# A change to a kernel

A Trainium2 kernel in raw Bass. Each change is traced through the code before it is run; then its result is given, and at the end why.

## The inputs

From the reference program:

~~~python
kernel_name = 'mk_decoder_postln_d1_seqx_r8_0944d7'
~~~

The reference program's inputs, by name, type and shape:

~~~text
x: float32 [4, 256, 256]
ctx_1024: float32 [4, 256, 128]
L0_attn_wq: float32 [256, 256]
L0_attn_bq: float32 [256]
L0_attn_wk: float32 [256, 256]
L0_attn_bk: float32 [256]
L0_attn_wv: float32 [256, 256]
L0_attn_bv: float32 [256]
L0_attn_wg: float32 [256, 256]
L0_attn_bg: float32 [256]
L0_attn_wo: float32 [256, 256]
L0_attn_bo: float32 [256]
L0_attn_gn_w: float32 [256]
L0_attn_gn_b: float32 [256]
L0_attn_gamma: float32 [16]
L0_xattn_in_proj_w: float32 [256, 128]
L0_xattn_conv_w: float32 [256, 4]
L0_xattn_conv_b: float32 [256]
L0_xattn_x_proj_w: float32 [40, 256]
L0_xattn_dt_proj_w: float32 [256, 8]
L0_xattn_dt_proj_b: float32 [256]
L0_xattn_A_log: float32 [256, 16]
L0_xattn_D: float32 [256]
L0_ffn_Wg: float32 [8, 256]
L0_ffn_W1: float32 [896, 256]
L0_ffn_W2: float32 [256, 896]
L0_ffn_W3: float32 [896, 256]
L0_ffn_A1: float32 [8, 32, 256]
L0_ffn_B1: float32 [8, 896, 32]
L0_ffn_A2: float32 [8, 32, 896]
L0_ffn_B2: float32 [8, 256, 32]
L0_ffn_A3: float32 [8, 32, 256]
L0_ffn_B3: float32 [8, 896, 32]
~~~

## The kernel

This version passes the check below. Parts that the changes do not touch are left out, as marked.

~~~python
import concourse.bass as bass
from concourse import mybir
from contextlib import ExitStack
B, S, H = 4, 256, 256
P = 128
NT, NH2 = S // P, H // P
HEADS, DH = 16, 16
GH = P // DH
DI, DS, DR, DC = 256, 16, 8, 4
E, R, F = 8, 32, 896
FM = F // P
EPS = 1e-5
NR = 2 * E + 2
UN = 2
UNITS = 2 * DS // UN
RING = 4
SKEW = 16
MASKS = 16 * (P // SKEW + 2)
CONSTS = 18 + E
VEC = {}
_at = 0
for _n, _w in (("bq", 2), ("bk", 2), ("bg", 2), ("gnw", 2), ("gnb", 2), ("cw", 2 * DC), ("cb", 2),
               ("dtb", 2), ("D", 2), ("alog", 2 * DS)):
    VEC[_n] = (_at, _at + _w)
    _at += _w
NVEC = _at
FFW = {}
_at = 0
for _n, _w in (("A1", 2 * 256), ("A3", 2 * 256), ("A2", FM * 256), ("W2", FM * H), ("B2", 2 * H)):
    FFW[_n] = (_at, _at + _w)
    _at += _w
NFFW = _at
SPLIT = ("W1", "W3", "B1", "B3")
BLOCK = F // 2
BLOCKS = len(SPLIT) * 2 * F // BLOCK
PER_W = 2 * F // BLOCK
FF_PIECES = [("W1",), ("W3",), ("B3",), ("A1", "A3"), ("A2",), ("W2",), ("B2",)]
PER = dict(
    x_in=16, xn_in=16, ctx_in=16, bc_out=16, b_in0=64, b_in1=64, c_in0=64, c_in1=64, y_out=16,
    gen_filled=21,
    conv_in=3, conv_step=6, conv_tanh=1, u_ready=1, dbl_ready=1, dt_parts=4, dt_exp=1, dt_log=1, dt_step=4,
# ... lines 42 to 48 stand in the diff
    xl_ready=1, am_ready=4, amh_ready=4, aml_ready=2, aml_pool=2,
    th_ready=14, s_ready=14, q3_ready=14, xs_ready=7, xsum_ready=7, xs_used=14,
    a2_ready=3, down_done=1, r3_ready=8, r3_pow=1, y_ready=2,
)
GIVEN = ("xs_used", "xsum_ready", "r3_ready", "a2_ready", "xs_ready", "s_ready", "q3_ready", "y_out")
READ = dict(IN=("conv_in", 3), Q=("q_ready", 2), K=("k_ready", 2), V=("v_ready", 4), DBL=("dbl_ready", 1),
            KN=("kd_ready", 1), DT=("dt_parts", 4), GATE=("gate_lin", 2), KV=("kv_ready", 1))
FIRST = ("IN", "Q", "DBL", "DT", "K", "V", "KN", "GATE", "KV")
LATER = ("IN", "Q", "DBL", "DT", "K", "V", "KN", "GATE", "KV")
GEN_END = [("sc_ready", i + 1) for i in range(8)] + [("gn_step", 6), ("gn_step", 9), ("r1_ready", 1), ("zT_ready", 1)]
G_SC = len(LATER)
(G_MEAN, G_VAR, G_OUT, G_Z) = range(G_SC + 8, G_SC + 12)
def order(b):
    return FIRST if b == 0 else LATER
MAIN = [(0, 0), (1, 0), (0, 1), (1, 1), (2, 0), (3, 0), (2, 1), (3, 1), (4, 0), (5, 0), (4, 1), (5, 1), (6, 0), (6, 1)]
XF = [("xl_ready", 1), ("lg_ready", 1), ("rtT_ready", 1), ("mk_ready", 1), ("mk_ready", 2), ("rw_ready", 1)] + [("q3_ready", n + 1) for n in range(len(MAIN))]
X_X2, X_LG, X_RT, X_MK, X_MD, X_RW, X_MAIN = range(7)
XF_BANK = [1, 0, 2, 0, 2, 0] + [(m + 1) % 2 for m, _ in MAIN]
XF_BANK_LAST = [1, 0, 2, 0, 2, 2] + [(m + 1) % 2 for m, _ in MAIN]
def xf_bank(fb, i):
    return (XF_BANK_LAST if fb == B - 1 else XF_BANK)[i]
HIGH_DVE = {1: (1, 0), 2: (1, 1), 3: (1, 2), 4: (1, 3)}
HIGH_ACT = {5: (3, 0), 6: (3, 1), 7: (3, 2), 8: (3, 3), 9: (2, 0), 10: (2, 1), 11: (2, 2), 12: (2, 3)}
LOW_POOL = {0: (0, 2), 1: (0, 3), 2: (1, 0), 3: (1, 1), 4: (1, 2), 5: (1, 3),
            8: (3, 0), 9: (3, 1), 10: (3, 2), 11: (3, 3), 12: (2, 0)}
HIGH_SEM = {0: ("dve_high", 0), 1: ("dve_high", PER_W), 2: ("act_high", PER_W), 3: ("act_high", 0)}
SCANS = [[0], [1], [2], [3, 4], [5], [6], [7], [8, 9], [10], [11, 12], [13, 14], [15], [], []]
SUMS = [[], [0], [1], [2], [3], [4, 5], [6], [7], [8], [9, 10], [11], [12], [13, 14], [15]]
DOWNS = {9: (0,), 10: (1, 2), 11: (3,), 12: (4,)}
DOWNS_LAST = {9: (0,), 10: (1,), 11: (2,)}
def downs(nb):
    return DOWNS if nb is not None else DOWNS_LAST
# ... lines 81 to 88 left out
def decoder_layer(nc, x, xT, ctxT, vec, rows, gamma, wattn, wssm, wdt, wroute, wff, wsp, out):
# ... lines 90 to 94 left out
    with ExitStack() as ctx:
        def sb(name, *shape, dtype=f32):
            return ctx.enter_context(nc.sbuf_tensor(name, list(shape), dtype))
# ... lines 98 to 131 left out
        dmask = sb("dmask", P, HEADS, P)
        qdec = sb("qdec", P, 2, P)
        ctx_sb = sb("ctx_sb", P, S)
        xpad = sb("xpad", P, 2, S + DC - 1)
        cv = sb("cv", P, 2, S)
        u = sb("u", P, 2, S)
        dbl = sb("dbl", DR + 2 * DS, S)
        yT = sb("yT", P, 2, S)
        dt_abs = yT
        dt_w = sb("dt_w", P, 2, S)
        dt_ln = dt_abs
        delta = dt_w
        du = cv
        brow = sb("brow", P, 2, UN, S)
        crow = sb("crow", P, 2, UN, S)
        decay = sb("decay", P, 2, UN, S)
        bT = sb("bT", P, NT, DS)
        ring = sb("ring", P, RING, UN, S)
        dt_pos = ring[:, 3]
        dt_e = ring[:, 1]
        cth = ring[:, 1]
        zT = yT
        xT_sb = sb("xT_sb", P, 2, S)
        xn_sb = sb("xn_sb", P, NT, H)
        q_sb = sb("q_sb", P, 2, S)
        qm = sb("qm", P, 2, 2, S)
        parity = sb("parity", P, 2)
        qd = sb("qd", P, 2, P)
        kT = sb("kT", P, 2, S)
        fth = sb("fth", P, 2, S)
        glin = fth
        gth = sb("gth", P, 2, S)
# ... lines 164 to 170 stand in the diff
        geps = sb("geps", P, 2, 2)
        gdev = sb("gdev", P, 2)
        gavg = sb("gavg", P, 2, 2)
        gsq = sb("gsq", P, 2)
        gvar = sb("gvar", P, 2)
        grs = sb("grs", P, 2)
        gscale = sb("gscale", P, 2)
        gms = sb("gms", P, 2)
        gshift = sb("gshift", P, 2)
        rlin = kT
        ro = rlin
        xb = xn_sb
        r1 = dt_w
        st = sb("st", P, NT, 6)
        ve = sb("ve", P, NT)
        mv = sb("mv", P, NT, 2)
        rs = sb("rs", P, NT)
        nm = sb("nm", P, NT)
        x1 = q_sb
        zth = rlin
        zs = zth
        r2 = r1
        x2 = sb("x2", P, NT, H)
        first_r1 = x2
        x2s = sb("x2s", P, 2, 2, S, dtype=f32r)
        lg = sb("lg", P, NT, E)
        le = sb("le", P, NT, E)
        pr = sb("pr", P, NT, E)
        eq = sb("eq", P, NT, E)
        mk1 = sb("mk1", P, NT, E)
        rt = sb("rt", P, NT, NR)
        mk0, md, ratio_high, ratio_low = rt[:, :, 0:E], rt[:, :, E:2 * E], rt[:, :, 2 * E], rt[:, :, 2 * E + 1]
        share = sb("share", P, NT)
        ratio = sb("ratio", P, NT)
        rtT = sb("rtT", NR, S, dtype=f32r)
        spreadw = sb("spreadw", NR, 5, P, dtype=f32r)
        t1 = sb("t1", P, NT)
        t2 = sb("t2", P, NT)
        top = sb("top", P, NT, 2)
        keep = sb("keep", P, NT, H)
        powrow = keep[0:HEADS, 0]
        xsum = sb("xsum", P, 2, S)
        work = sb("work", P, 14 * S)
        raw = [work[:, i * 2 * F:(i + 1) * 2 * F] for i in range(2)]
        b3_raw = [ap.rearrange("p k t -> p (k t)") for ap in (keep[:], xsum[:], cv[:], u[:])]
        spread_raw = work[0:NR, 4 * 2 * S:4 * 2 * S + 5 * P]
        tiles = lambda i, n: work[:, 2 * S * i:2 * S * (i + n)]
        xs = tiles(0, 2).rearrange("p (n t) -> p n t", n=4)
        a2m = tiles(2, 2).rearrange("p (k n t) -> p k n t", k=2, n=2)
        am_full = tiles(0, 4).rearrange("p (k n t) -> p k n t", k=4, n=2)
        mkT = tiles(4, 2).rearrange("p (k n t) -> p k n t", k=2, n=2)
        fq = tiles(6, 1).rearrange("p (n t) -> p n t", n=2)
        ratioT = sb("ratioT", P, S)
        am = sb("am", P, 2, 4, 2, S, dtype=f32r)
# ... lines 225 to 231 stand in the diff
        ve3 = sb("ve3", P, NT)
        mv3 = sb("mv3", P, NT, 2)
        rs3 = sb("rs3", P, NT)
        yo = keep
        gen = [ps(f"gen{i}", P, 512) for i in range(2)]
        xf = [ps(f"xf{i}", P, 2, S) for i in range(2)]
        a2p = [ps(f"a2p{i}", P, 2, S) for i in range(2)]
        ret = ps("ret", P, 2, S)
        acc = ps("acc", P, 2, S)
        xf.append(acc)
        duT, bT_ps = a2p[0], a2p[1]
        drives = [xf[0], xf[1], a2p[1]]
        dub = [brow[:, 0], brow[:, 1], crow[:, 0], crow[:, 1]]
        first_c = am[:].bitcast(f32).rearrange("p a k n t -> p (a k n) t")
        wflat = wsplit[:].rearrange("p q w t f -> p q w (t f)")
        sem = {n: ctx.enter_context(nc.semaphore(n)) for n in PER}
        for n in ("w_vec", "w_rows", "w_gamma", "w_attn", "w_ssm", "w_dt", "w_route", "w_ff", "pow_out", "mask_in",
                  "pool_const", "dve_const", "act_const", "pow_step", "spread_const", "w_raw0", "w_raw1", "w_rawb", "act_high", "dve_high", "w_low", "dve_low", "c_first0", "c_first1",
                  "bT_filled", "bT_ready", "duT_filled", "dub_ready"):
            sem[n] = ctx.enter_context(nc.semaphore(n))
        block = ctx.enter_context(nc.Block())
        def raw_block(w, c):
            return b3_raw[c][:, 0:BLOCK] if w == 3 else raw[w % 2][:, c * BLOCK:(c + 1) * BLOCK]
        def gen_at(b, i):
            return i % 2 if b == 0 or i < G_SC + 8 else 0
        def decay_of(b, i):
            return v3(gen[1][:], S) if b > 0 and i in BANKED else decay[:, SLOT.get(i, i % 2) if b > 0 else i % 2]
        def need(eng, name, b, n):
            value = b * PER[name] + n
            if value > 0:
                eng.wait_ge(sem[name], value + (name in GIVEN))
        def need_out(eng, b, units):
# ... lines 264 to 354 left out
        def _(pool):
# ... lines 356 to 372 left out
            pool.memset(vpad[:], 0.0).then_inc(pc, 1)
# ... lines 374 to 401 left out
            def decayed_queries(b):
# ... lines 403 to 406 left out
                pool.tensor_tensor(qd[:], q_sb[:, :, P:], qdec[:], ALU.mult).then_inc(sem["qd_ready"], 1)
            def bias(b):
                need(pool, "xn_in", b, 16)
                pool.tensor_tensor(xb[:], xn_sb[:], bo_row.unsqueeze(1).broadcast_to([P, NT, H]), ALU.add
                                   ).then_inc(sem["xb_ready"], 1)
# ... lines 412 to 427 left out
            def gated(b):
                need(pool, "ro_lin", b, 2)
                need(pool, "gate_ready", b, 1)
                pool.tensor_tensor(ro[:], rlin[:], gate[:], ALU.mult).then_inc(sem["ro_ready"], 1)
            def first(b, nb):
# ... lines 433 to 436 left out
                for i in range(UNITS):
                    first_times_c(b, i)
                    if i == 6:
                        root(b, gvar, grs, "gn_step", 9, "gn_pow")
# ... lines 441 to 446 left out
            def stage(b, fb, nb):
# ... lines 448 to 450 left out
                    need(pool, "dt_step", b, 4)
                    pool.tensor_tensor(du[:], delta[:], u[:], ALU.mult).then_inc(sem["du_ready"], 1)
                    drive_unit(b, 0)
                    drive_unit(b, 1)
                    decayed_queries(b)
                need(pool, "am_ready", fb, 4)
                pool.tensor_tensor(mkT[:, 1], mkT[:, 0], mkT[:, 1], ALU.add).then_inc(sem["mk1_ready"], 1)
                for i in (2, 3):
                    need(pool, "amh_ready", fb, i + 1)
                    slot = AM_ORDER[i]
                    pool.tensor_tensor(am[:, 1, slot], am_full[:, slot], am[:, 0, slot], ALU.subtract
                                       ).then_inc(sem["aml_pool"], 1)
                for n, (m, k) in enumerate(MAIN):
                    if b is not None:
                        if n == 7:
                            root(b, gvar, grs, "gn_step", 9, "gn_pow")
                        if n == 8:
                            gated(b)
                        if n == 11:
                            root(b, ve, rs, "r1_ready", 7, "r1_pow")
                        for i in SCANS[n]:
                            if i + 2 < UNITS:
                                drive_unit(b, i + 2)
                        if n == 3:
                            bias(b)
                    if k == 1:
                        if m == 0:
                            need(pool, "rw_ready", fb, 1)
                        need(pool, "q3_ready", fb, n + 1)
                        need(pool, "xs_used", fb, max(n - 3, 0))
                        need(pool, "xsum_ready", fb, MAIN[n - 4][0] + 1 if n >= 4 else 0)
                        pool.tensor_tensor(xs[:, n % 4], fq[:, m % 2], ratioT[:], ALU.mult).then_inc(sem["xs_ready"], 1)
                        early = MAIN.index((m, 0))
                        need(pool, "xs_ready", fb, m + 1)
                        if b is not None and m == 2:
                            need(pool, "av_done", b, 4)
                        pool.tensor_tensor(xsums[m], xs[:, early % 4], xs[:, n % 4], ALU.add
                                           ).then_inc(sem["xsum_ready"], 1)
                    if b is not None:
                        for i in SCANS[n][1:]:
                            times_c(b, i)
                    if b is not None and n == 13:
                        root(b, ve, rs, "r2_ready", 9, "r2_pow")
                if b is None:
                    root(fb, ve3, rs3, "r3_ready", 8, "r3_pow")
            pool.wait_ge(pc, CONSTS)
            batches(pool, first, stage)
        @block.scalar
        def _(act):
            act.wait_ge(sem["w_vec"], 16)
            act.activation(nega[:], v_("alog").rearrange("p (j n) -> p j n", j=2), ACT.Exp).then_inc(sem["act_const"], 1)
            act.wait_ge(sem["dve_const"], 3)
            act.wait_ge(sem["pool_const"], 1)
            def decays(b, i):
                j, c = i % 2, i // 2
                if i == 0:
                    need(act, "dt_step", b, 4)
                to = decay_of(b, i)
                if b == 0 or i not in BANKED:
                    need(act, "state_ready", b, {9: 4, 12: 5, 14: 10}.get(i, max(i - 1, 0)) if b > 0 else max(i - 1, 0))
                elif i == BANKED[0]:
                    need(act, "sc_ready", b, 7)
                    act.activation(to[:, :, 0:1], mhalf[:].unsqueeze(2), ACT.Copy, scale=0.0)
                else:
                    need(act, "state_ready", b, max(k for k in BANKED if k < i) + 1)
                for n in range(UN):
                    s_ = c * UN + n
                    act.activation(to[:, n, 1:], delta[:, j, 1:], ACT.Exp, scale=nega[:, j, s_:s_ + 1]
                                   ).then_inc(sem["decay_ready"], 1)
            def bank(b, name):
                i = G_Z if name == "Z" else order(b).index(name)
# ... lines 522 to 533 left out
            def queries(b):
                g = bank(b, "Q")
                need(act, "qd_ready", b, 0)
# ... lines 537 to 619 left out
            def norm_lin(b):
                need(act, "gn_step", b, 12)
                for t in range(2):
                    act.activation(rlin[:, t], ret[:, t], ACT.Identity, bias=gshift[:, t:t + 1],
                                   scale=gscale[:, t:t + 1]).then_inc(sem["ro_lin"], 1)
# ... lines 625 to 753 left out
        def _(pe):
            def mm(o, l, r, **kw):
                return pe.matmul(o, l, r, skip_group_check=True, **kw)
# ... lines 757 to 783 left out
            def project(b, name, w):
                g = gen_bank(b, name, S)
                for t in range(2):
                    for k in range(2):
                        last = mm(g[:, t], w[:, k, t * P:(t + 1) * P], xT_sb[:, k], start=(k == 0), stop=(k == 1))
                last.then_inc(sem["gen_filled"], 1)
            def context(b):
                need(pe, "ctx_in", b, 16)
                g = gen_bank(b, "IN", S)
                for j in range(2):
                    last = mm(g[:, j], w_in[:, j * P:(j + 1) * P], ctx_sb[:], start=True, stop=True)
                last.then_inc(sem["gen_filled"], 1)
            def low_rank(b):
                g = gen_bank(b, "DBL", S)
                need(pe, "u_ready", b, 1)
                for j in range(2):
                    last = mm(g[0:DR + 2 * DS, 0], w_xp[:, j], u[:, j], start=(j == 0), stop=(j == 1))
                last.then_inc(sem["gen_filled"], 1)
            def rates(b):
                need(pe, "u_ready", b, 1)
                for t in range(NT):
                    for j in range(2):
                        last = mm(bT_ps[:, 0, t * DS:(t + 1) * DS], u[:, j, t * P:(t + 1) * P], w_xp[:, j, DR:DR + DS],
# ... lines 807 to 826 left out
            def step_size(b):
                g = gen_bank(b, "DT", S)
                need(pe, "dbl_ready", b, 1)
                for j in range(2):
                    last = mm(g[:, j], wdt_sb[:, j * P:(j + 1) * P], dbl[0:DR, :], start=True, stop=True)
                last.then_inc(sem["gen_filled"], 1)
            def token_values(b):
                g = gen_bank(b, "V", H)
                for t in range(NT):
                    for k in range(2):
                        last = mm(g[:, t], xT_sb[:, k, t * P:(t + 1) * P], wv[:, k], start=(k == 0), stop=(k == 1))
# ... lines 838 to 844 left out
            def chunk_state(b):
# ... lines 846 to 848 left out
                for t in range(2):
                    for p_ in range(2):
                        last = mm(g[:, t], kd[:, t * P:(t + 1) * P], vpad[:, 0, p_, t * P:(t + 1) * P],
                                  start=(p_ == 0), stop=(p_ == 1))
                last.then_inc(sem["gen_filled"], 1)
            def flip_add(cols, src, first, last):
                for t in range(NT):
                    done = mm(acc[:, t, cols], src[:, t * P:(t + 1) * P], ident[:], is_transpose=True,
# ... lines 857 to 871 left out
            def base(fb, n):
# ... lines 873 to 878 left out
                for half in range(2):
                    for t in range(2):
                        for i, (wp, xp) in enumerate(PARTS):
                            mm(xf[XF_BANK[X_MAIN + n]][:, half], wsplit[:, wp, half, t, m * P:(m + 1) * P], x2s[:, xp, t],
                               start=(half == 0 and t == 0 and i == 0), stop=False)
            def hidden(fb, n, based):
# ... lines 885 to 891 left out
                for half in range(2):
# ... lines 893 to 899 left out
                    for t in range(2):
                        for wp, xp in PARTS:
                            last = mm(o[:, half], wsplit[:, wp, 2 + half, t, fs_], am[:, xp, 2 * half + k, t], start=False,
                                      stop=(t == 1 and wp == 1))
                last.then_inc(sem["xf_filled"], 1)
            def shrink(fb, n):
                m, k = MAIN[n]
                if k == 0:
                    need(pe, "q3_ready", fb, n + 1)
                else:
                    need(pe, "xs_ready", fb, m + 1)
                if n == 0:
                    need(pe, "am_ready", fb, 4)
                for t in range(2):
                    last = mm(a2p[k][:, t], A2[:, m, t * P:(t + 1) * P], xs[:, n % 4], start=(m == 0 and t == 0),
                              stop=(m == FM - 1))
                last.then_inc(sem["xs_used"], 1)
            def down(fb, m):
                need(pe, "xsum_ready", fb, m + 1)
                for t in range(NT):
                    mm(ret[:, t], xsums[m][:, t * P:(t + 1) * P], W2[:, m], start=(m == 0 and t == 0), stop=False)
            def spread_rows(fb, i):
                xf_free(fb, i)
                for t in range(1 if i == X_RW else 2):
                    last = mm(xf[xf_bank(fb, i)][:, t], spreadw[:, 2 * (i - X_MK) + t], rtT[:], start=True, stop=True)
                last.then_inc(sem["xf_filled"], 1)
            def scores(b, r):
                t = r // 2
                if r == 0:
                    need(pe, "k_ready", b, 2)
                need(pe, "qm_ready", b, t + 1)
                for k in range(2):
                    gen_free(b, G_SC + 2 * r + k)
                for chunk in range(2):
                    cs = slice(chunk * P, (chunk + 1) * P)
                    for k in range(2):
                        i, w = 2 * r + k, 2 * (r % 2) + k
                        rows = slice(32 * w, 32 * w + 32)
                        done = mm(gen[(G_SC + i) % 2][:, chunk * S:(chunk + 1) * S].rearrange("p (a i) -> p a i", a=2),
# ... lines 939 to 965 stand in the diff
                need(pe, "r2_ready", b, 1)
                g = v3(gen[gen_at(b, G_Z)][:], H)
                for t in range(NT):
                    for j in range(2):
                        last = pe.transpose(g[:, t, j * P:(j + 1) * P], zs[:, j, t * P:(t + 1) * P], ident[:])
                last.then_inc(sem["gen_filled"], 1)
            def group_mean(b):
                gen_free(b, G_MEAN)
                need(pe, "gn_step", b, 5)
                mm(gen[gen_at(b, G_MEAN)][:, 0:4], headavg[:], gmv[:].rearrange("p t s -> p (t s)"), start=True, stop=True
                   ).then_inc(sem["gen_filled"], 1)
            def group_var(b):
                gen_free(b, G_VAR)
                need(pe, "gn_step", b, 8)
                mm(gen[gen_at(b, G_VAR)][:, 0:2], headavg[:], gsq[:], start=True, stop=True).then_inc(sem["gen_filled"], 1)
            def attention_out(b):
                gen_free(b, G_OUT)
                need(pe, "ro_ready", b, 1)
                g = v3(gen[gen_at(b, G_OUT)][:], H)
                for t in range(NT):
                    for k in range(2):
                        last = mm(g[:, t], ro[:, k, t * P:(t + 1) * P], wo[:, k], start=(k == 0), stop=(k == 1))
                last.then_inc(sem["gen_filled"], 1)
            def expert_inputs(half, w):
                for t in range(2):
                    for k in range(2):
                        last = mm(a2p[half][:, t], w[:, k, t * P:(t + 1) * P], x2T[:, k], start=(k == 0), stop=(k == 1))
                last.then_inc(sem["a_filled"], 1)
            def first(b, nb):
                pe.wait_ge(sem["w_ssm"], 16)
                context(b)
                pe.wait_ge(sem["w_attn"], 16)
                need(pe, "x_in", b, 16)
                project(b, "Q", wq)
                low_rank(b)
                rates(b)
                pe.wait_ge(sem["w_dt"], 16)
                step_size(b)
                project(b, "K", wk)
                token_values(b)
                pe.wait_ge(sem["pool_const"], CONSTS)
                token_keys(b)
                project(b, "GATE", wg)
                flip_inputs(b)
                drive(b, 0)
                drive(b, 1)
                chunk_state(b)
# ... lines 1013 to 1020 stand in the diff
                        drive(b, 2)
                        start_y(b, None)
                    else:
                        add_states(b, i - 1)
                    if i == 5:
                        group_mean(b)
                    if i == 6:
                        group_var(b)
                    if i == 9:
                        attention_out(b)
                    if i == 14:
                        token_z(b)
                context(nb)
                add_states(b, UNITS - 1)
                need(pe, "x_in", nb, 16)
                project(nb, "Q", wq)
                seam(b, None, None)
                low_rank(nb)
            def flip_x2(fb):
                xf_free(fb, X_X2)
                need(pe, "x2_ready", fb, 2)
                o = xf[XF_BANK[X_X2]]
                for t in range(NT):
                    for k in range(2):
                        last = pe.transpose(o[:, k, t * P:(t + 1) * P], x2[:, t, k * P:(k + 1) * P], ident[:])
                last.then_inc(sem["xf_filled"], 1)
            def logits(fb):
                xf_free(fb, X_LG)
                need(pe, "x2T_ready", fb, 1)
                pe.wait_ge(sem["w_route"], 16)
                for t in range(NT):
                    for k in range(2):
                        last = mm(xf[XF_BANK[X_LG]][:, 0, t * E:(t + 1) * E], x2T[:, k, t * P:(t + 1) * P], wroute_sb[:, k],
                                  start=(k == 0), stop=(k == 1))
                last.then_inc(sem["xf_filled"], 1)
            def end_sum(fb):
                need(pe, "a2_ready", fb, 3)
                for t in range(NT):
                    for k in range(2):
                        last = mm(ret[:, t], a2m[:, 0, k, t * P:(t + 1) * P], B2[:, k], start=False, stop=(k == 1))
                last.then_inc(sem["down_done"], 1)
            def seam(b, fb, nb):
# ... lines 1063 to 1066 left out
                if fb is not None:
                    for m in range(sum(len(ms) for ms in downs(nb).values()), FM - (nb is not None)):
# ... lines 1069 to 1081 left out
                    need(pe, "state_ready", b, UNITS)
                expert_inputs(0, A1)
                if nb is not None:
                    low_rank(nb)
                    if fb is not None:
                        end_sum(fb)
            def later(b, fb):
                if b is not None:
                    step_size(b)
                expert_inputs(1, A3)
                xf_free(fb, X_RT)
                need(pe, "rt_step", fb, 16)
                for n in range(NT):
                    last = mm(xf[XF_BANK[X_RT]][0:NR, 0, n * P:(n + 1) * P], rt[:, n], ident[:], start=True, stop=True)
                last.then_inc(sem["xf_filled"], 1)
                base(fb, 0)
                need(pe, "rtT_ready", fb, 1)
                spread_rows(fb, X_MK)
                spread_rows(fb, X_MD)
                if b is not None:
                    project(b, "K", wk)
                    token_values(b)
                    token_keys(b)
                else:
                    base(fb, 1)
                spread_rows(fb, X_RW)
                if b is not None:
                    project(b, "GATE", wg)
                    chunk_state(b)
                    scores(b, 0)
            def stage(b, fb, nb):
                later(b, fb)
# ... lines 1114 to 1121 stand in the diff
                    if n >= LAG:
                        shrink(fb, n - LAG + (n == len(MAIN) - 1))
                        if b is None and MAIN[n - LAG][1] == 1:
                            if MAIN[n - LAG][0] == 0:
                                need(pe, "rw_ready", fb, 1)
                                need(pe, "r3_ready", fb, 0)
                            down(fb, MAIN[n - LAG][0])
                    if b is not None:
                        if n == len(MAIN) - 1:
                            token_z(b)
                        if n == 0:
                            start_y(b, fb)
                        else:
                            for i in SUMS[n]:
                                add_states(b, i)
                        if n == 5:
                            group_mean(b)
                        if n == 6:
                            group_var(b)
                        if n == 9:
                            attention_out(b)
                            need(pe, "ro_lin", b, 2)
                        for m in downs(nb).get(n, ()):
                            down(fb, m)
                shrink(fb, len(MAIN) - 1)
                if b is not None:
                    seam(b, fb, nb)
                else:
                    down(fb, FM - 1)
                    end_sum(fb)
            batches(pe, first, stage)
        @block.vector
        def _(dve):
# ... lines 1155 to 1189 left out
            def token_values(b):
                g = bank(b, "V", H)
                pairs = lambda ap: ap.rearrange("p (w a d) -> p w a d", a=2, d=DH)
                for t in range(NT):
                    for p_ in range(2):
                        dve.tensor_tensor(pairs(vpad[:, t, p_])[:, :, p_], pairs(g[:, t])[:, :, p_],
                                          pairs(bv_row)[:, :, p_], ALU.add).then_inc(sem["v_ready"], 1)
# ... lines 1197 to 1203 left out
                step_sum(b)
            def step_small(b):
                need(dve, "dt_exp", b, 1)
                dve.tensor_scalar(dt_w[:], dt_e, 1.0, -1.0, ALU.add, ALU.add).then_inc(sem["dt_step"], 1)
                need(dve, "dt_step", b, 1)
                dve.tensor_tensor(dt_w[:], dt_e, dt_w[:], ALU.subtract).then_inc(sem["dt_step"], 1)
            def step_sum(b):
                need(dve, "dt_step", b, 2)
                need(dve, "dt_log", b, 1)
                dve.tensor_tensor(dt_w[:], dt_w[:], dt_ln[:], ALU.add).then_inc(sem["dt_step"], 1)
                need(dve, "dt_step", b, 3)
                need(dve, "dt_parts", b, 4)
                dve.tensor_tensor(delta[:], dt_w[:], dt_pos[:], ALU.add).then_inc(sem["dt_step"], 1)
            def chunk_state(b):
                g = bank(b, "KV", P)
                dve.tensor_tensor(kv[:], g[:, 0:2], headblk[:].unsqueeze(1).broadcast_to([P, 2, P]), ALU.mult
                                  ).then_inc(sem["kv_ready"], 1)
            def gate_silu(b):
                need(dve, "gate_tanh", b, 1)
                dve.scalar_tensor_tensor(gate[:], gth[:], 1.0, glin[:], ALU.add, ALU.mult).then_inc(sem["gate_ready"], 1)
            def scan(b, i):
                flat = lambda ap: ap.rearrange("p n t -> p (n t)")
                need(dve, "decay_ready", b, UN * (MADE.index(i) + 1))
                need(dve, "drive_ready", b, i + 1)
                unit = flat(ring[:, i % RING])
                dve.tensor_tensor_scan(unit, flat(decay_of(b, i)), unit, 0.0,
                                       ALU.mult, ALU.add).then_inc(sem["state_ready"], 1)
            def times_c(b, i):
                j, c = i % 2, i // 2
                need(dve, f"c_in{c % 2}", b - 1, 16 * (c // 2 + 1))
                need(dve, "state_ready", b, i + 1)
                unit = ring[:, i % RING]
# ... lines 1236 to 1243 stand in the diff
            def masked_inputs(fb, which):
                for i in which:
                    slot = AM_ORDER[i]
                    need(dve, "mk_ready", fb, slot % 2 + 1)
                    dve.tensor_tensor(am_full[:, slot], a2p[slot // 2][:], mkT[:, slot % 2], ALU.mult
                                      ).then_inc(sem["am_ready"], 1)
            def norm_stats(b, src, st_, mv_, ve_, ready, n):
                need(dve, ready, b, n)
                for t in range(NT):
                    dve.bn_stats(st_[:, t], src[:, t]).then_inc(sem[ready], 1)
                need(dve, ready, b, n + 2)
                dve.memset(ve_[:], EPS).then_inc(sem[ready], 1)
                for t in range(NT):
                    dve.bn_aggr(mv_[:, t], st_[:, t]).then_inc(sem[ready], 1)
                need(dve, ready, b, n + 5)
                dve.tensor_tensor(ve_[:], mv_[:, :, 1], ve_[:], ALU.add).then_inc(sem[ready], 1)
            def norm_shift(b, mv_, rs_, nm_, pow_, done):
                need(dve, pow_, b, 1)
                dve.scalar_tensor_tensor(nm_[:], mv_[:, :, 0], -1.0, rs_[:], ALU.mult, ALU.mult).then_inc(sem[done], 1)
            def norm_apply(b, src, mv_, rs_, dst, pow_, done):
                need(dve, pow_, b, 1)
                for t in range(NT):
                    dve.tensor_scalar(dst[:, t], src[:, t], mv_[:, t, 0:1], rs_[:, t:t + 1], ALU.subtract, ALU.mult
                                      ).then_inc(sem[done], 1)
            def first_scan(b, i):
                flat = lambda ap: ap.rearrange("p n t -> p (n t)")
                need(dve, "decay_ready", b, UN * (i + 1))
                need(dve, "drive_ready", b, i + 1)
                if i >= RING:
                    need(dve, "y_part", b, i - RING + 2)
                dve.tensor_tensor_scan(flat(ring[:, i % RING]), flat(decay[:, i % 2]), flat(drives[i % 3][:]), 0.0,
                                       ALU.mult, ALU.add).then_inc(sem["state_ready"], 1)
# ... lines 1276 to 1326 left out
                route(b, 1)
            def end_sum(fb):
                need(dve, "down_done", fb, 1)
                need(dve, "keep_ready", fb, 1)
                for t in range(NT):
                    dve.scalar_tensor_tensor(r3[:, t], ret[:, t], share[:, t:t + 1], keep[:, t], ALU.mult, ALU.add
                                             ).then_inc(sem["r3_ready"], 1)
            def later(b, fb):
                if fb > 0:
                    end_sum(fb - 1)
                if b is not None:
                    step_small(b)
                if fb > 0:
                    norm_stats(fb - 1, r3, st3, mv3, ve3, "r3_ready", 2)
                if b is not None:
                    step_sum(b)
                if fb > 0:
                    norm_apply(fb - 1, r3, mv3, rs3, yo, "r3_pow", "y_ready")
                need(dve, "a_filled", fb, 2)
                dve.wait_ge(sem["w_low"], BLOCKS - PER_W + 1)
                masked_inputs(fb, (0, 1))
                if b is not None:
                    token_values(b)
                    token_keys(b)
                for i in range(2):
                    need(dve, "amh_ready", fb, i + 1)
                    slot = AM_ORDER[i]
                    dve.tensor_tensor(am[:, 1, slot], am_full[:, slot], am[:, 0, slot], ALU.subtract
                                      ).then_inc(sem["aml_ready"], 1)
                if b is not None:
                    chunk_state(b)
                masked_inputs(fb, (2, 3))
# ... lines 1359 to 1365 stand in the diff
                dve.memset(geps[:, :, 1], EPS).then_inc(sem["gn_step"], 1)
                for t in range(2):
                    dve.bn_aggr(gmv[:, t], gst[:, t]).then_inc(sem["gn_step"], 1)
            def group_mean(b):
                need(dve, "gen_filled", b, G_MEAN + 1)
                dve.tensor_tensor(gavg[:], gen[gen_at(b, G_MEAN)][:, 0:4].rearrange("p (t s) -> p t s", t=2), geps[:],
                                  ALU.add).then_inc(sem["gn_step"], 1)
                need(dve, "gn_step", b, 6)
                dve.tensor_tensor(gdev[:], gmv[:, :, 0], gavg[:, :, 0], ALU.subtract).then_inc(sem["gn_step"], 1)
                need(dve, "gn_step", b, 7)
                dve.tensor_tensor(gsq[:], gdev[:], gdev[:], ALU.mult).then_inc(sem["gn_step"], 1)
            def group_var(b):
                need(dve, "gen_filled", b, G_VAR + 1)
                dve.tensor_tensor(gvar[:], gen[gen_at(b, G_VAR)][:, 0:2], gavg[:, :, 1], ALU.add).then_inc(sem["gn_step"], 1)
            def group_scale(b):
                need(dve, "gn_pow", b, 1)
                dve.tensor_tensor(gscale[:], grs[:], v_("gnw"), ALU.mult).then_inc(sem["gn_step"], 1)
                need(dve, "gn_step", b, 10)
                dve.tensor_tensor(gms[:], gscale[:], gavg[:, :, 0], ALU.mult).then_inc(sem["gn_step"], 1)
                need(dve, "gn_step", b, 11)
                dve.tensor_tensor(gshift[:], v_("gnb"), gms[:], ALU.subtract).then_inc(sem["gn_step"], 1)
            def attended(b, r1):
                g = bank(b, G_OUT, H)
                need(dve, "xb_ready", b, 1)
                dve.tensor_tensor(r1[:], g, xb[:], ALU.add).then_inc(sem["r1_ready"], 1)
                norm_stats(b, r1, st, mv, ve, "r1_ready", 1)
            def z_gate(b):
                need(dve, "z_tanh", b, 1)
                dve.scalar_tensor_tensor(zs[:], zth[:], 1.0, x1[:], ALU.add, ALU.mult).then_inc(sem["r2_ready"], 1)
            def crossed(b):
                need(dve, "y_part", b, UNITS + 1)
                need(dve, "zT_ready", b, 1)
# ... lines 1398 to 1509 left out
                    did(dve.tensor_tensor(ratio_low, ratio[:], ratio_high, ALU.subtract))
                if part_ == 2:
                    did(dve.tensor_tensor(t1[:], top[:, :, 0], top[:, :, 1], ALU.add))
                    did(dve.reciprocal(t2[:], t1[:]))
                    did(dve.scalar_tensor_tensor(share[:], top[:, :, 0], 0.5, t2[:], ALU.mult, ALU.mult))
            batches(dve, first, stage)
def kernel(**inputs):
    import numpy as np
    import concourse.bacc as bacc
    from concourse import mybir
    from concourse.bass_utils import run_bass_kernel_spmd
    a = {k: np.asarray(v) for k, v in inputs.items()}
    g = lambda n: a["L0_" + n]
    def cols(m):
        m = m.reshape(m.shape[0], -1)
        return m.reshape(-1, P, m.shape[1]).transpose(1, 0, 2).reshape(P, -1)
    flatT = lambda m: m.reshape(-1, m.shape[-1]).T
    vecs = np.concatenate([cols(g(n)) for n in ("attn_bq", "attn_bk", "attn_bg", "attn_gn_w", "attn_gn_b", "xattn_conv_w",
                                                "xattn_conv_b", "xattn_dt_proj_b", "xattn_D", "xattn_A_log")], axis=1)
    rows = np.stack([g("attn_bv"), g("attn_bo")])
    wattn = np.concatenate([cols(g(n)) for n in ("attn_wq", "attn_wk", "attn_wv", "attn_wg", "attn_wo")], axis=1)
    wssm = np.concatenate([flatT(g("xattn_in_proj_w")), cols(flatT(g("xattn_x_proj_w")))], axis=1)
    lora = lambda m: m.transpose(0, 2, 1).reshape(E * R, -1)
    wff = np.concatenate([cols(m) for m in (
        flatT(g("ffn_A1")), flatT(g("ffn_A3")), flatT(g("ffn_A2")), flatT(g("ffn_W2")), lora(g("ffn_B2")))], axis=1)
    x = a["x"]
    arrays = {
        "x": x.reshape(B, NT, P, H).transpose(0, 2, 1, 3),
        "xT": x.transpose(0, 2, 1).reshape(B, 2, P, S).transpose(0, 2, 1, 3),
        "ctxT": a["ctx_1024"].transpose(0, 2, 1),
        "vec": vecs, "rows": rows, "gamma": g("attn_gamma").reshape(HEADS, 1), "wattn": wattn, "wssm": wssm,
        "wdt": flatT(g("xattn_dt_proj_w")), "wroute": cols(flatT(g("ffn_Wg"))), "wff": wff,
# ... lines 1542 to 1548 stand in the diff
    got = run_bass_kernel_spmd(nc, [arrays], core_ids=[0]).results[0]["out_y"]
    return got.transpose(0, 2, 1, 3).reshape(B, S, H)
~~~

## The check

Each version is built for the chip and then run in the instruction-level simulator with its race detector on. The run must end, and the outputs must be finite and agree with the reference within bounds. A version can fail by a data race, a semaphore race, a deadlock, NaN or inf, wrong values, a read of memory that it has not written, or a refusal by the build. The simulator fills memory that was never written with NaN and refuses most reads of bytes that still belong to an earlier tile.

## Change 1, to the kernel above

~~~diff
--- before.py
+++ after.py
@@ -42,7 +42,7 @@
     du_ready=1, decay_ready=2 * DS, drive_ready=UNITS, state_ready=UNITS, out_ready=UNITS, out_dve=UNITS - 4, out_pool=4,
     y_init=2, y_part=UNITS + 1, zT_ready=1,
     q_ready=2, qm_ready=2, qd_ready=1, k_ready=2, gate_lin=2, gate_tanh=1, gate_ready=1, v_ready=4, kd_ready=1,
-    kv_ready=1, sc_ready=8, av_done=4, gn_step=12, gn_pow=1, ro_lin=2, ro_ready=1, xb_ready=1,
+    kv_ready=1, sc_ready=8, av_done=2, gn_step=12, gn_pow=1, ro_lin=2, ro_ready=1, xb_ready=1,
     r1_ready=7, r1_pow=1, r1_shift=1, r2_shift=1, x1_ready=2, z_tanh=1, r2_ready=9, r2_pow=1, x2_ready=2, x2T_ready=2,
     lg_ready=1, lg_exp=1, rt_step=19,
     xf_filled=20, a_filled=2, rtT_ready=1, mk_ready=2, rw_ready=1, keep_ready=1, mk1_ready=1,
@@ -164,7 +164,7 @@
         gate = gth
         vpad = sb("vpad", P, NT, 2, H)
         kv = sb("kv", P, 2, P)
-        sc = sb("sc", P, 2, 4, P)
+        sc = sb("sc", P, 4, 4, P)
         kd = sc[:, 0, 0:2].rearrange("p a i -> p (a i)")
         gst = sb("gst", P, 2, 6)
         gmv = sb("gmv", P, 2, 2)
@@ -225,7 +225,7 @@
         fs = fth
         x2T = xsum
         xsums = [xsum[:, m] for m in range(2)]
-        xsums += [sc[:, s // 2, 2 * (s % 2):2 * (s % 2) + 2].rearrange("p h i -> p (h i)") for s in range(4)]
+        xsums += [sc[:, k, 0:2].rearrange("p h i -> p (h i)") for k in range(4)]
         xsums += [qd[:].rearrange("p t i -> p (t i)")]
         r3 = keep
         st3 = sb("st3", P, NT, 6)
@@ -939,27 +939,26 @@
                                   kT[rows, t, cs], qm[rows, t, :, cs], start=True, stop=True)
                         if chunk == 1:
                             done.then_inc(sem["gen_filled"], 1)
-            def values(b, r):
-                t = r // 2
-                need(pe, "sc_ready", b, 2 * r + 2)
-                if r == 0:
+            def values(b, t):
+                need(pe, "sc_ready", b, 4 * t + 4)
+                if t == 0:
                     need(pe, "ro_lin", b, 0)
                     if b > 1:
                         need(pe, "r3_ready", b - 2, 2)
                     need(pe, "v_ready", b, 4)
+                else:
+                    need(pe, "kv_ready", b, 1)
+                    need(pe, "qd_ready", b, 1)
                 for chunk in range(2):
                     cs = slice(chunk * P, (chunk + 1) * P)
                     for p_ in range(2):
-                        for k in range(2):
-                            w = 2 * (r % 2) + k
+                        for w in range(4):
                             last = mm(ret[32 * w:32 * w + 32, t, cs],
-                                      vpad[:, chunk, p_, t * P + 32 * w:t * P + 32 * w + 32], sc[:, k, 2 * chunk + p_],
+                                      vpad[:, chunk, p_, t * P + 32 * w:t * P + 32 * w + 32], sc[:, w, 2 * chunk + p_],
                                       start=(t == 0 and chunk == 0 and p_ == 0), stop=(p_ == 1 and chunk == 0))
-                if r % 2 == 1:
-                    if r == 1:
-                        need(pe, "kv_ready", b, 1)
-                        need(pe, "qd_ready", b, 1)
-                    last = mm(ret[:, t, P:], kv[:, t], qd[:, t], start=False, stop=True)
+                if t == 1:
+                    for k in range(2):
+                        last = mm(ret[:, k, P:], kv[:, k], qd[:, k], start=False, stop=True)
                 last.then_inc(sem["av_done"], 1)
             def token_z(b):
                 gen_free(b, G_Z)
@@ -1013,8 +1012,8 @@
                 for i in range(UNITS):
                     if i > 0 and i + 2 < UNITS:
                         drive(b, i + 2)
-                    if 1 <= i <= 4:
-                        values(b, i - 1)
+                    if i in (2, 4):
+                        values(b, i // 2 - 1)
                     if i < 4:
                         scores(b, i)
                     if i == 0:
@@ -1114,8 +1113,8 @@
                 for n in range(len(MAIN)):
                     if n == len(MAIN) - 1:
                         shrink(fb, n - LAG)
-                    if b is not None and 1 <= n <= 4:
-                        values(b, n - 1)
+                    if b is not None and n in (2, 4):
+                        values(b, n // 2 - 1)
                     if b is not None and 1 <= n < 4:
                         scores(b, n)
                     hidden(fb, n, n == 0 or n == 1 and b is None)
@@ -1236,8 +1235,8 @@
                 dve.tensor_tensor(unit, unit, crow[:, c % 2], ALU.mult).then_inc(sem["out_dve"], 1)
             def decayed(b, i):
                 need(dve, "gen_filled", b, G_SC + i + 1)
-                need(dve, "av_done", b, i // 2)
-                dve.tensor_tensor(sc[:, i % 2].rearrange("p (c a) i -> p c a i", c=2),
+                need(dve, "av_done", b, i // 4)
+                dve.tensor_tensor(sc[:, i % 4].rearrange("p (c a) i -> p c a i", c=2),
                                   gen[(G_SC + i) % 2][:].rearrange("p (c a i) -> p c a i", c=2, a=2),
                                   dmask[:, 2 * i:2 * i + 2].unsqueeze(1).broadcast_to([P, 2, 2, P]),
                                   ALU.mult).then_inc(sem["sc_ready"], 1)
@@ -1359,7 +1358,7 @@
                 if b is not None:
                     gate_silu(b)
             def group_stats(b):
-                need(dve, "av_done", b, 4)
+                need(dve, "av_done", b, 2)
                 for t in range(2):
                     dve.bn_stats(gst[:, t], ret[:, t]).then_inc(sem["gn_step"], 1)
                 need(dve, "gn_step", b, 2)
@@ -1542,7 +1541,7 @@
         "wsp": np.stack([cols(m) for m in (flatT(g("ffn_W1")), flatT(g("ffn_W3")), lora(g("ffn_B1")), lora(g("ffn_B3")))]),
     }
     arrays = {"in_" + k: np.ascontiguousarray(v) for k, v in arrays.items()}
-    nc = bacc.Bacc("TRN2", target_bir_lowering=False, num_devices=1)
+    nc = bacc.Bacc("TRN2", target_bir_lowering=False, num_devices=1, dynamic_dma_scratch_size=2048)
     args = [nc.dram_tensor(k, v.shape, mybir.dt.from_np(v.dtype), kind="ExternalInput").ap() for k, v in arrays.items()]
     out = nc.dram_tensor("out_y", (B, P, NT, H), mybir.dt.float32, kind="ExternalOutput").ap()
     decoder_layer(nc, *args, out)
~~~

### Trace

1. The hunks, in order.
   - `PER`: `av_done` goes from 4 to 2 per batch.
   - `sc`: shape goes from [P,2,4,P] to [P,4,4,P]. `kd` stays an alias of `sc[:, 0, 0:2]`.
   - `xsums[2..5]`: now `sc[:, k, 0:2]`, k = 0..3.
   - PE `values`: takes t instead of r, loops over four quadrants w, reads `sc[:, w]`, writes the `ret` bank, and moves the `kv`/`qd` matmuls to t = 1. Waits on `sc_ready`, `kv_ready` and `qd_ready` change; `av_done` is incremented once per call.
   - PE `first` and `stage`: `values` is called at steps 2 and 4.
   - DVE `decayed`: slot i % 4, wait `i // 4`.
   - DVE `group_stats`: waits `av_done` 2.
   - Host: `dynamic_dma_scratch_size=2048`.

2. Space. `sc` goes from 2·4·128·4 = 4096 bytes to 8192 bytes per partition, a growth of 4 KiB. The Trainium skill's SBUF page gives 224 KiB active less a 16 KiB descriptor scratch. The new argument names a smaller scratch, 2048. The total cannot be formed because many allocations are left out. Nothing printed shows an overflow.

3. Slot mapping. `scores(b, r)` makes i = 2r + k and w = 2(r % 2) + k. For r = 0: i = 0,1 and w = 0,1. For r = 1: i = 2,3 and w = 2,3. For r = 3: i = 6,7 and w = 2,3. So w = i % 4, and `decayed` writes `sc[:, i % 4]`. Call t = 0 reads heads i = 0..3 and t = 1 reads i = 4..7. The `vpad` columns t·128 + 32w agree with `ret[32w.., t]`. The data pairing closes.

4. Are the four slots full when read? `need(pe, "sc_ready", b, 4 * t + 4)`, with `GIVEN` adding one (`sc_ready` is not in `GIVEN`, so it adds nothing), gives 8b + 4 and 8b + 8. In batch 0, PE calls `values(0, 0)` at i = 2, after `scores(0)` and `scores(1)` have been issued, so `decayed` 0..3 can all run with `av_done` wait 0. `scores(2)` feeds `decayed(4)`, which waits for `0 + 4 // 4` = 1, met by `values(0, 0)`. It overwrites slot 0 only after that. After `scores(3)` at i = 3, `values(0, 1)` at i = 4 sees `sc_ready` 8. No cycle here.

5. PSUM flags in `ret`. Each w is one 32-partition quadrant. At t = 0, chunk = 0, p_ = 0 each quadrant gets one `start`, clearing its bits over the whole bank, as the Trainium skill's PSUM page describes. Chunk 1 then overwrites with p_ = 0 and adds with p_ = 1. At t = 1, no `start` is issued, so its columns are clear and are overwritten first. Afterwards `mm(ret[:, k, P:], kv[:, k], qd[:, k], start=False, ...)` adds to both halves, where the bits are set in all quadrants. `ret[:, 0, P:]` used to receive this between r = 1 and r = 2; the sum is the same. The waits on `kv_ready` and `qd_ready` stand ahead of it in the t = 1 call. This closes.

6. `group_stats` waits for 2b + 2, which is the second call of that batch: full `ret`. Closed by `need(dve, "av_done", b, 2)`.

7. The alias `xsums`. Which wait protects `sc` from the Pool write of `xsums[2]`? The Pool `stage` code, which no hunk touches, reads:
   `if b is not None and m == 2: need(pool, "av_done", b, 4)`.
   `need` computes `value = b * PER[name] + n`. With the old PER this was 4b + 4, all four calls of batch b. With the new PER it is 2b + 4. For the wait to mean "batch b done" the value would have to be 2b + 2. Does anything in batch b raise the count to 2b + 4?

8. Count `av_done` by hand. Batch 0 in `first`: calls at i = 2 and i = 4 give 2. The first `stage` with b = 1, fb = 0: calls at n = 2 and n = 4 give 4. No other increment of `av_done` is in the printed code; `last.then_inc(sem["av_done"], 1)` stands once, in `values`. Pool reaches k = 1, m = 2 at MAIN entry n = 6, which is (2, 1). It waits for 1·2 + 4 = 6. The count stands at 4.

9. Could PE go on to batch 2 and supply the missing two? `values(2, ·)` is in the next `stage`, which PE enters after finishing this one. Pool stops after issuing the multiply for m = 2, so `xs_ready` receives its third increment for this batch but no fourth, and the `xsum_ready` increment for m = 2 is never issued. PE, still in `stage(1, 0)`, ends with `shrink(fb, len(MAIN) - 1)`, where (m, k) = (6, 1): `need(pe, "xs_ready", fb, m + 1)` asks for 7, plus the given one. The earlier shrink of (3, 1), n = 7, already asks for 4 plus one. The value of `LAG` is left out, but the final `shrink` is unconditional, so PE cannot leave the stage on any value. `down(fb, 2)` at n = 10 likewise needs the missing `xsum_ready`.

10. Could the Pool wait be skipped? `b is not None` holds for b = 1, and `value > 0` holds for 6, so `eng.wait_ge` is issued. Pool takes its own stream in order, so the later xs multiplies stay behind it. Pool waits for PE's next-batch `values`, and PE waits for Pool's xs: a closed cycle, on every schedule.

11. Remaining places. `xsums[3..5]` moved to slots 1..3, all overwritten only after the same Pool wait, and before that the wait is too strong, not too weak. `kd` and `xsums[2]` keep the same bytes. The next batch's `decayed` writes follow `gen_filled` from scores that PE issues after the stage's `down` calls, so no new overlap appears in printed lines. Other `av_done` waits may stand in omitted lines; they are not needed for the finding.

12. Weighing. Batch 0 in `first` runs through, and stage 1 proceeds up to MAIN step 6 with correct slots and flags. There the stale constant 4 asks for `av_done` 6 when at most 4 can exist. No earlier race or wrong value was found on the printed lines. The forecast is a deadlock between Pool and PE in the first `stage`.

Verdict before the run: it deadlocks (chance of passing: 2 in 100).

### Result

The version deadlocked.

~~~text
DeadlockException: Deadlock detected!
simulate(): machine quiescent with 20 timeline(s) still parked — deadlock:
  Core 0: PE waits for PL, PL waits for PE.
  Core 0: PE is stuck at I-2305 (Matmult, kernel.py:756): xs_ready (Sem174) is 4 and must be >= 5. PL I-431 (TensorTensor, kernel.py:482) would add 1, but comes 6 instructions after I-420, where PL is stuck; 24 more instructions would add to it.
  Core 0: PL is stu
~~~

## Trying a fix

Steps 7 to 10 found this: `need(pool, "av_done", b, 4)` asks for 6 in batch 1, where only 4 arrive. PE's `xs_ready` at 4, needing 5, is `shrink` for m = 3; the cut message leaves PL's own wait unshown. The repair asks for 2.

~~~diff
--- before.py
+++ after.py
@@ -484,5 +484,5 @@
                         need(pool, "xs_ready", fb, m + 1)
                         if b is not None and m == 2:
-                            need(pool, "av_done", b, 4)
+                            need(pool, "av_done", b, 2)
                         pool.tensor_tensor(xsums[m], xs[:, early % 4], xs[:, n % 4], ALU.add
                                            ).then_inc(sem["xsum_ready"], 1)
~~~

The wait becomes 2b + 2, reached by `values(b, 1)` at n = 4, before Pool's sum for m = 2 at n = 6. It still covers every read of `sc` and `qd` in batch b, so the sums in slots 0 to 3 and in `qd` stay protected. The remaining risk is another `av_done` count in left-out lines, or a race over the moved slots in later batches that the deadlock hid; the printed waits show neither. Chance of passing: 88 in 100.

The patched version passed the check.

The run confirms a pass in the simulator with every hunk of the change kept; the patched version was not run on a chip. The patch cures the fault: 2b + 2 is the full count of `values` calls through batch b, so it adds no needless order and gives up nothing of the change. The forecast's "every read of `sc` and `qd` in batch b" is too wide: it holds for the reads in `values`, while `down` reads the sums there later.

## Why change 1 failed

A wait written as `value = b * PER[name] + n` means "batch b is done" only when n is the new `PER` entry. Before the change `av_done=4` made Pool's wait 4b + 4, all four calls of `values`; that guarded the overwrite of `sc` by `xsums[2]`, and the later sums stood behind it in Pool's stream. A chip would hang too, since an unsatisfiable semaphore wait is a cause of hangs that the Trainium skill's page on debugging hangs lists (not run).

The trace in hindsight. The forecast of a deadlock was right. Steps 7 and 8 decided it, and step 9 named the reported wait with "already asks for 4 plus one". That PE cannot leave the stage holds for any `LAG`; that PE meets this wait before the others that lack Pool's increments, such as `ro_ready` in `attention_out` at n = 9, depends on the left-out `LAG`. Step 3 calls i = 0..3 heads; each i is a pair of heads, as `dmask[:, 2 * i:2 * i + 2]` shows, and its slot mapping stands. Step 2 left the space open; the build reaching simulation settles it. Step 11 rested partly on left-out lines for later overwrites of `sc` and for other `av_done` waits; the pass of the patched version showed no fault there in simulation.

To carry over. When a change alters how many increments a semaphore gets per batch, recompute every wait on it across all engines, including those in code that no hunk touches, for batch 0 and for a later batch.
